# A change to a kernel

A Trainium2 kernel in Tile for eight cores. Each change is traced through the code before it is run; then its result is given, and at the end why.

## The inputs

From the reference program:

~~~python
kernel_name = 'mk_seq_postln_d1_jaxref_r4_1a6f00'
~~~

The reference program's inputs, by name, type and shape, before any split over the cores:

~~~text
L0_attn_hidden_states: bfloat16 [8, 512, 256]
L0_attn_Wq: bfloat16 [256, 256]
L0_attn_Wk: bfloat16 [256, 256]
L0_attn_fc1_w: bfloat16 [16, 1]
L0_attn_fc1_b: bfloat16 [16]
L0_attn_fc2_w: bfloat16 [256, 16]
L0_attn_fc2_b: bfloat16 [256]
L0_ffn_P_w: bfloat16 [64, 256]
L0_ffn_U1: bfloat16 [12, 64]
L0_ffn_U2: bfloat16 [12, 64]
L0_ffn_U3: bfloat16 [12, 64]
L0_ffn_W1: bfloat16 [12, 256, 256]
L0_ffn_W2: bfloat16 [12, 256, 256]
L0_ffn_b2: bfloat16 [12, 256]
~~~

## The kernel

This version passes the check below.

~~~python
import math
import ml_dtypes
import numpy as np
import concourse.bass as bass
import concourse.tile as tile
from concourse import mybir
from concourse.libnrt import (
    PhysicalAddress,
    get_dma_mask_from_physical,
    logical_to_physical_core_id,
)
BF = mybir.dt.bfloat16
F32 = mybir.dt.float32
U32 = mybir.dt.uint32
ALU = mybir.AluOpType
ACT = mybir.ActivationFunctionType
ET = mybir.EngineType
CORES = ("core_a", "core_b", "hbm")
NE = 12
KS = 3
ND = 32
def input_shard_spec():
    return {"L0_attn_hidden_states": (CORES, None, None)}
def _consts():
    bf = ml_dtypes.bfloat16
    p = np.arange(128)
    ident = np.eye(128, dtype=np.float32)
    cm = np.eye(256, dtype=np.float32) - 1.0 / 256.0
    cm = cm.reshape(2, 128, 256).transpose(1, 0, 2).reshape(128, 512)
    mask = np.where(p[None, :] > p[:, None], -1e30, 0.0).astype(np.float32)
    iota = np.tile(np.arange(NE, dtype=np.float32) / 64.0, (128, 2))
    mats = np.concatenate([ident, mask, cm, iota], axis=1).astype(bf)
    inv_freq = (np.float32(32.0) ** (-np.arange(0, 256, 2, dtype=np.float32) / np.float32(256))).astype(np.float32)
    ang = (np.arange(512, dtype=np.float32)[None, :] * inv_freq[:, None]).astype(np.float32)
    rope = np.concatenate([np.cos(ang), np.sin(ang)], axis=1).astype(bf)
    return mats, rope
def kernel(tc, ins, outs):
    nc = tc.nc
    out = outs[0]
    g = {k.replace("L0_attn_", "").replace("L0_ffn_", ""): v[(slice(None),) * len(v.shape)]
         for k, v in ins.items()}
    x = g["hidden_states"].flatten_outer_dims()
    mats_np, rope_np = _consts()
    mats_d = nc.inline_tensor(mats_np, name="mats")
    rope_d = nc.inline_tensor(rope_np, name="ropetab")
    with (
        tc.sbuf_pool(name="cst", bufs=1) as cst,
        tc.psum_pool(name="pmm", bufs=3) as pmm,
        tc.psum_pool(name="pacc", bufs=1) as pacc,
        tc.psum_pool(name="pwarm", bufs=1) as pwarm,
        tc.manual_schedule(),
    ):
        def sb(shape, dt, name):
            return cst.tile(shape, dt, name=name)
        def bank(name):
            return pmm.tile([128, 512], F32, name=name, tag="mm")
        def abank(k, name, shape=(128, 512), dt=F32):
            return pacc.tile(list(shape), dt, name=name, tag="a%d" % k)
        mm = nc.tensor.matmul
        xt = sb([128, 2, 512], BF, "xt")
        wqkt = sb([128, 2, 2, 256], BF, "wqkt")
        wt = [sb([128, 2, NE * 256], BF, "wt%d" % li) for li in range(2)]
        mats = sb([128, 792], BF, "mats_sb")
        rope = sb([128, 2, 512], BF, "rope_sb")
        wb = sb([128, 2, 17], BF, "wb")
        fc2n = sb([128, 2, 49], BF, "fc2n")
        u_sb = sb([36, 64], BF, "u_sb")
        pw = sb([64, 256], BF, "pw")
        b2 = sb([128, 256], BF, "b2sb")
        warm = sb([128, 512], BF, "warm")
        nc.vector.memset(warm[:], 0.0)
        nc.vector.memset(wb[:, 0], 0.0)
        nc.vector.memset(wb[:, 1], 1.0)
        nc.vector.memset(fc2n[:], 0.0)
        nc.vector.memset(b2[:], 0.0)
        nc.sync.dma_start_transpose(out=xt[:], in_=x[:, :])
        nc.sync.dma_start_transpose(out=wqkt[:, 0], in_=g["Wq"][:, :])
        nc.sync.dma_start_transpose(out=wqkt[:, 1], in_=g["Wk"][:, :])
        for li in range(2):
            w_flat = g["W%d" % (li + 1)].flatten_outer_dims()
            for r0 in range(0, NE * 256, 1536):
                nc.sync.dma_start_transpose(out=wt[li][:, :, r0:r0 + 1536], in_=w_flat[r0:r0 + 1536, :])
        with nc.allow_non_contiguous_dma(reason="tiny columns"):
            nc.scalar.dma_start(out=mats[:], in_=mats_d[:, :])
            for k in range(3):
                nc.scalar.dma_start(out=u_sb[k * 12:(k + 1) * 12, :], in_=g["U%d" % (k + 1)][:, :])
            nc.scalar.preload_act_table_set("natural_log_exp_and_others")
            nc.scalar.dma_start(out=rope[:], in_=rope_d[:, :].rearrange("p (a t) -> p a t", a=2))
            nc.gpsimd.dma_start(out=pw[:], in_=g["P_w"][:, :])
            nc.gpsimd.dma_start(out=fc2n[:, :, 0:16], in_=g["fc2_w"].rearrange("(c p) j -> p c j", p=128))
            nc.gpsimd.dma_start(
                out=fc2n[:, :, 16:17], in_=g["fc2_b"][:].rearrange("(c p o) -> p c o", p=128, o=1))
            nc.gpsimd.dma_start(out=wb[:, 0, 0:16], in_=g["fc1_w"].rearrange("j o -> o j").to_broadcast([128, 16]))
            nc.gpsimd.dma_start(out=wb[:, 1, 0:16], in_=g["fc1_b"][:].unsqueeze(0).to_broadcast([128, 16]))
            nc.gpsimd.dma_start(out=b2[24:36, :], in_=g["b2"][:, :])
        ident = mats[:, 0:128]
        maskn = mats[:, 128:256]
        cm = mats[:, 256:768].rearrange("p (c d) -> p c d", c=2)
        iota = mats[0:1, 768:792]
        ones1 = sb([128, 1], BF, "ones1")
        nc.vector.memset(ones1[:], 1.0)
        onesr = sb([128, 1], BF, "onesr")
        nc.vector.memset(onesr[:], 1.0)
        nc.vector.memset(onesr[0:ND, :], 0.0)
        ones256 = sb([128, 1], BF, "ones256")
        nc.vector.memset(ones256[:], 1.0 / 256.0)
        mhalf = sb([128, 4], F32, "mhalf")
        nc.vector.memset(mhalf[:], -0.5)
        lnc = sb([128, 3], F32, "lnc")
        nc.vector.memset(lnc[:, 0:1], 1e-5 * 2.0 ** -64)
        nc.vector.memset(lnc[:, 1:2], -32.0 * math.log(2.0))
        nc.vector.memset(lnc[:, 2:3], 32.0 * math.log(2.0))
        recv = [sb([128, 7, 256], BF, "recv%d" % i) for i in range(4)]
        wps = pwarm.tile([128, 512], F32, name="wps", tag="w")
        def busy(k, dst=None):
            dst = dst or wps
            for _ in range(k):
                mm(dst[:], lhsT=warm[:, 0:128], rhs=warm[:], start=True, stop=True)
        busy(9)
        pmean = sb([64, 1], F32, "pmean")
        pchi = sb([64, 256], BF, "pchi")
        pclo = sb([64, 256], BF, "pclo")
        nc.vector.reduce_sum(pmean[:], pw[:], axis=mybir.AxisListType.X)
        nc.vector.tensor_scalar_mul(pmean[:], pmean[:], 1.0 / 256.0)
        nc.vector.tensor_scalar(out=pchi[:], in0=pw[:], scalar1=pmean[:], scalar2=None, op0=ALU.subtract)
        nc.vector.scalar_tensor_tensor(out=pclo[:], in0=pw[:], scalar=pmean[:], in1=pchi[:],
                                       op0=ALU.subtract, op1=ALU.subtract)
        ut_ps = abank(0, "ut_ps", (128, 1024), BF)
        nc.tensor.transpose(ut_ps[0:64, 0:36], u_sb[:], mats[0:36, 0:36])
        ut = sb([64, 36], BF, "ut")
        nc.vector.tensor_copy(ut[:], ut_ps[0:64, 0:36])
        gps = abank(0, "g_ps")
        for c in range(2):
            for k, p_ in enumerate((pchi, pclo)):
                mm(gps[:, c * 36:(c + 1) * 36], lhsT=p_[:, c * 128:(c + 1) * 128], rhs=ut[:],
                   start=(c == 0 and k == 0), stop=(c == 1 and k == 1))
        ghi = sb([128, 2, 36], BF, "ghi")
        glo = sb([128, 2, 36], BF, "glo")
        gv = gps[:, 0:72].rearrange("p (c k) -> p c k", c=2)
        nc.vector.tensor_copy(ghi[:], gv)
        nc.vector.tensor_sub(glo[:], gv, ghi[:])
        nc.vector.tensor_copy(fc2n[:, :, 32:49], fc2n[:, :, 0:17])
        iotaf = sb([1, 24], F32, "iotaf")
        nc.vector.tensor_scalar_add(iotaf[:], iota, 512.0 - ND)
        GRP = ((0, 1), (1, 3))
        TS = [slice(i0 * 128, (i0 + T) * 128) for i0, T in GRP]
        NT = [T * 128 for _, T in GRP]
        rqk = sb([128, 2, 2, 512], BF, "rqk")
        o_sb = sb([128, 4], F32, "o_sb")
        qk = [sb([128, 2, 2, n], BF, "qk%d" % h) for h, n in enumerate(NT)]
        m1 = [sb([128, 4, n], BF, "m1%d" % h) for h, n in enumerate(NT)]
        m2 = [sb([128, 4, n], BF, "m2%d" % h) for h, n in enumerate(NT)]
        def qk_mm(h):
            n, ts = NT[h], TS[h]
            ps = None
            for oc in range(2):
                for a in range(2):
                    if h == 1:
                        ps = abank(3, "qk_ps") if oc + a == 0 else bank("qk_ps")
                    elif ps is None:
                        ps = abank(1, "qkA_ps")
                    k = 0 if h == 1 else oc * 2 + a
                    o = ps[:, k * n:(k + 1) * n]
                    for dc in range(2):
                        mm(o, lhsT=wqkt[:, a, dc, oc * 128:(oc + 1) * 128], rhs=xt[:, dc, ts],
                           start=(dc == 0), stop=(dc == 1))
                    if h == 1:
                        nc.scalar.copy(qk[h][:, oc, a], o)
            if h == 0:
                nc.scalar.copy(qk[h][:], ps[:].rearrange("p (b a t) -> p b a t", a=2, b=2))
        def rope_mul(h, b, k, eng):
            n, ts = NT[h], TS[h]
            s = slice(2 * b, 2 * b + 2)
            for m in ((m1, m2)[k],):
                eng.tensor_mul(m[h][:, s], qk[h][:, b], rope[:, k, ts].unsqueeze(1).to_broadcast([128, 2, n]))
        def rope_add(h):
            nc.vector.tensor_sub(rqk[:, 0, :, TS[h]], m1[h][:, 0:2], m2[h][:, 2:4])
            nc.vector.tensor_add(rqk[:, 1, :, TS[h]], m1[h][:, 2:4], m2[h][:, 0:2])
        def scores(i):
            ps = abank(3, "s_ps") if i == 3 else bank("s_ps")
            n = (i + 1) * 128
            for dh in range(2):
                mm(ps[:, 0:n], lhsT=rqk[:, dh, 0, i * 128:n], rhs=rqk[:, dh, 1, 0:n],
                   start=(dh == 0), stop=False)
            mm(ps[:, i * 128:n], lhsT=ident, rhs=maskn, start=False, stop=True)
            return ps
        def expsum(i, ps):
            n = (i + 1) * 128
            junk = cst.tile([128, 512], BF, name="junk", tag="junk", bufs=2)
            nc.scalar.activation(out=junk[:, 0:n], in_=ps[:, 0:n], func=ACT.Exp, scale=1.0 / 16.0,
                                 accum_out=o_sb[:, i:i + 1])
        qk_mm(0)
        qk_mm(1)
        V, P = nc.vector, nc.gpsimd
        for b in range(2):
            for k in range(2):
                rope_mul(0, b, k, V)
        rope_add(0)
        fps = abank(2, "f_ps")
        for c in range(2):
            mm(fps[0:49, 0:256], lhsT=fc2n[:, c, :], rhs=cm[:, c, :], start=(c == 0), stop=(c == 1))
        hps = abank(0, "h_ps")
        for c in range(2):
            for k, g_ in enumerate((ghi, glo)):
                mm(hps[0:49, 0:36], lhsT=fc2n[:, c, :], rhs=g_[:, c, :],
                   start=(c == 0 and k == 0), stop=(c == 1 and k == 1))
        s0 = scores(0)
        expsum(0, s0)
        busy(1)
        fhi = sb([49, 256], BF, "fhi")
        flo = sb([49, 256], BF, "flo")
        hhi = sb([49, 36], BF, "hhi")
        hlo = sb([49, 36], BF, "hlo")
        nc.scalar.copy(fhi[:], fps[0:49, 0:256])
        nc.vector.tensor_copy(hhi[:], hps[0:49, 0:36])
        nc.vector.tensor_sub(hlo[:], hps[0:49, 0:36], hhi[:])
        rope_mul(1, 0, 1, P)
        rope_mul(1, 0, 0, V)
        class R:
            pass
        rs_ = []
        uh = sb([128, 2, 512], BF, "uch")
        for h in range(2):
            r = R()
            T, n = GRP[h][1], NT[h]
            r.T, r.n, r.i0 = T, n, GRP[h][0]
            r.r32 = sb([128, T, 17], F32, "r32_%d" % h)
            r.rhl = sb([128, T, 49], BF, "rhl%d" % h)
            nc.gpsimd.memset(r.rhl[:], 0.0)
            r.rt = sb([49, n], BF, "rt%d" % h)
            r.sq = sb([128, 2, n], BF, "sq%d" % h)
            r.uh = uh[:, :, TS[h]]
            r.ve = sb([128, T], F32, "ve%d" % h)
            r.eps = sb([128, T], F32, "eps%d" % h)
            r.ln = sb([128, T], F32, "ln%d" % h)
            r.sc = sb([128, T, 3], F32, "sc%d" % h)
            r.rstd = r.sc[:, :, 0]
            G = 3 * T
            r.m8 = sb([128, G, 8], F32, "m8_%d" % h)
            r.dm = sb([128, G, 12], F32, "dm%d" % h)
            r.mk = sb([128, G, 12], BF, "mk%d" % h)
            r.ssum = sb([128, G], F32, "ssum%d" % h)
            r.cw = sb([128, T, 36], BF, "c_%d" % h)
            rs_.append(r)
        def z_x(h):
            r = rs_[h]
            r.zp = abank(1 + h, "z_ps%d" % h)
            for t in range(r.T):
                tk = slice((r.i0 + t) * 128, (r.i0 + t + 1) * 128)
                for c in range(2):
                    for k, g_ in enumerate((ghi, glo)):
                        mm(r.zp[:, t * 36:(t + 1) * 36], lhsT=xt[:, c, tk], rhs=g_[:, c, :],
                           start=(t == 0 and c == 0 and k == 0), stop=False)
        def uc_x(h):
            r = rs_[h]
            if h == 0:
                b = r.ucb = abank(0, "uc_ps0")
                r.uc = [b[:, 0:128], b[:, 128:256]]
            else:
                r.uc = [abank(k, "uc_ps%d" % (k + 1))[:, 0:r.n] for k in range(2)]
            for c in range(2):
                for dc in range(2):
                    mm(r.uc[c], lhsT=cm[:, dc, c * 128:(c + 1) * 128], rhs=xt[:, dc, TS[h]],
                       start=(dc == 0 and (h == 1 or c == 0)), stop=False)
        def hid(h, t):
            r = rs_[h]
            i = r.i0 + t
            nc.vector.scalar_tensor_tensor(out=r.r32[:, t], in0=wb[:, 0], scalar=o_sb[:, i:i + 1],
                                           in1=wb[:, 1], op0=ALU.mult, op1=ALU.add)
        def hid_hi(h):
            r = rs_[h]
            nc.vector.tensor_scalar_max(r.rhl[:, :, 0:17], r.r32[:], 0.0)
        def hid_lo(h):
            r = rs_[h]
            nc.vector.scalar_tensor_tensor(out=r.rhl[:, :, 32:49], in0=r.r32[:], scalar=0.0,
                                           in1=r.rhl[:, :, 0:17], op0=ALU.max, op1=ALU.subtract)
            r.tps = pmm.tile([128, 1024], BF, name="rt_ps", tag="mm")
            for t in range(r.T):
                nc.tensor.transpose(r.tps[0:49, t * 128:(t + 1) * 128], r.rhl[:, t], ident)
        def hid_copy(h):
            r = rs_[h]
            nc.scalar.copy(r.rt[:], r.tps[0:49, 0:r.n])
        def z_r(h):
            r = rs_[h]
            for k, h_ in enumerate((hhi, hlo)):
                for t in range(r.T):
                    mm(r.zp[:, t * 36:(t + 1) * 36], lhsT=r.rt[:, t * 128:(t + 1) * 128], rhs=h_[:],
                       start=False, stop=(k == 1 and t == r.T - 1))
        def uc_r(h):
            r = rs_[h]
            for c in range(2):
                cs = slice(c * 128, (c + 1) * 128)
                mm(r.uc[c], lhsT=fhi[:, cs], rhs=r.rt[:], start=False, stop=False)
                mm(r.uc[c], lhsT=flo[:, cs], rhs=r.rt[:], start=False, stop=(h == 1 or c == 1))
        def uc_copy(h):
            r = rs_[h]
            nc.scalar.copy(r.uh, r.ucb[:, 0:256].rearrange("p (c t) -> p c t", c=2))
            nc.scalar.activation(out=r.sq[:], in_=r.uh, func=ACT.Square)
        def uc_copy_act(h):
            r = rs_[h]
            for c in range(2):
                nc.scalar.copy(uh[:, c, TS[h]], r.uc[c])
        def square_dve(h):
            r = rs_[h]
            for c in range(2):
                nc.vector.tensor_mul(r.sq[:, c], uh[:, c, TS[h]], uh[:, c, TS[h]])
        def var(h):
            r = rs_[h]
            r.var = wps if h else abank(3, "var_ps")
            for t in range(r.T):
                for c in range(2):
                    mm(r.var[:, t:t + 1], lhsT=r.sq[:, c, t * 128:(t + 1) * 128], rhs=ones256[:],
                       start=(t == 0 and c == 0), stop=(t == r.T - 1 and c == 1))
        def rstd(h):
            r = rs_[h]
            if h == 1:
                nc.scalar.activation(out=r.ln[:], in_=r.var[:, 0:r.T], func=ACT.Ln, bias=lnc[:, 0:1],
                                     scale=2.0 ** -64)
                nc.scalar.activation(out=r.rstd, in_=r.ln[:], func=ACT.Exp, scale=-0.5, bias=lnc[:, 1:2])
                nc.scalar.activation(out=r.sc[:, :, 1:3], in_=r.ln[:].unsqueeze(2).to_broadcast([128, r.T, 2]),
                                     func=ACT.Exp, scale=0.5, bias=lnc[:, 2:3])
                return
            nc.vector.tensor_scalar_add(r.ve[:], r.var[:, 0:r.T], 1e-5)
            nc.gpsimd.tensor_tensor(out=r.rstd, in0=r.ve[:], in1=mhalf[:, 0:r.T], op=ALU.pow)
        def top3(h):
            r = rs_[h]
            G = 3 * r.T
            zv = r.zp[:, 0:36 * r.T].rearrange("p (s e) -> p s e", s=G)
            for s in range(G):
                nc.vector.max(out=r.m8[:, s, :], in_=r.zp[:, s * 12:(s + 1) * 12])
            nc.vector.tensor_tensor(out=r.mk[:], in0=zv, in1=r.m8[:, :, 2:3].to_broadcast([128, G, 12]),
                                    op=ALU.is_lt)
            nc.vector.tensor_sub(r.dm[:], zv, r.m8[:, :, 0:1].to_broadcast([128, G, 12]))
        def mask(h):
            r = rs_[h]
            nc.vector.scalar_tensor_tensor(out=r.dm[:], in0=r.mk[:], scalar=-1e30, in1=r.dm[:],
                                           op0=ALU.mult, op1=ALU.add)
        def scale_exp(h):
            r = rs_[h]
            if h == 0:
                nc.scalar.activation(out=r.dm[:], in_=r.dm[:], func=ACT.Exp, scale=r.sc[:, 0, 0:1])
                return
            dmt = r.dm[:].rearrange("p (t s) e -> p t (s e)", t=r.T)
            nc.vector.tensor_mul(dmt, dmt, r.rstd.unsqueeze(2).to_broadcast([128, r.T, 36]))
            nc.scalar.activation(out=r.dm[:], in_=r.dm[:], func=ACT.Exp)
        def std(h):
            r = rs_[h]
            nc.vector.tensor_mul(r.sc[:, :, 1:3], r.ve[:].unsqueeze(2).to_broadcast([128, r.T, 2]),
                                 r.sc[:, :, 0:1].to_broadcast([128, r.T, 2]))
            nc.vector.tensor_scalar_mul(r.eps[:], r.ve[:], 1e-5)
        def weights_steps(h):
            r = rs_[h]
            T = r.T
            sv = r.ssum[:].rearrange("p (t s) -> p t s", t=T)
            return [
                lambda: nc.vector.reduce_sum(r.ssum[:], r.dm[:], axis=mybir.AxisListType.X),
                lambda: nc.vector.reciprocal(r.ssum[:], r.ssum[:]),
                lambda: nc.vector.tensor_mul(sv, sv, r.sc[:]),
                lambda: nc.vector.tensor_mul(
                    r.cw[:].rearrange("p t (s e) -> p t s e", s=3),
                    r.dm[:].rearrange("p (t s) e -> p t s e", t=T),
                    sv.unsqueeze(3).to_broadcast([128, T, 3, 12])),
            ]
        key = sb([1, 24], F32, "key")
        k8 = sb([1, 2, 8], F32, "k8")
        pk = sb([1, 24], U32, "pk")
        def count():
            cps = bank("cnt_ps")
            for t in range(4):
                r, k = (rs_[1], 3 * (t - 1)) if t else (rs_[0], 0)
                mm(cps[0:1, 0:24], lhsT=(ones1 if t else onesr)[:],
                   rhs=r.mk[:, k:k + 2, :].rearrange("p s e -> p (s e)"), start=(t == 0), stop=(t == 3))
            return cps
        def rank_steps(cps):
            def idx_(k):
                return lambda: nc.vector.max_index(out=pk[:, k * KS:k * KS + 8], in_max=k8[:, k, :],
                                                   in_values=key[:, k * 12:(k + 1) * 12])
            def top_(k):
                return lambda: nc.vector.max(out=k8[:, k, :], in_=key[:, k * 12:(k + 1) * 12])
            return [
                lambda: nc.vector.tensor_sub(key[:], iotaf[:], cps[0:1, 0:24]),
                top_(0), top_(1), idx_(0), idx_(1),
                lambda: nc.vector.tensor_tensor(out=pk[:, 2 * KS:2 * KS + 1], in0=k8[:, 0, KS:KS + 1],
                                                in1=k8[:, 1, KS:KS + 1], op=ALU.max),
            ]
        why = "indices of the 12-wide maxima are below 12, and a count is at most 512 tokens"
        def load(n0, n1, engines, top):
            return nc.values_load_multi_w_load_instructions(
                pk[0:1, n0:n1], engines=engines, min_val=0, max_val=top,
                skip_runtime_bounds_check_because=why)[1]
        def cw_bcast(t, col):
            c = rs_[1].cw[:, t - 1, col] if t else rs_[0].cw[:, 0, col]
            return c.to_broadcast([128, 128])
        diag = [sb([ND, NE, ND], BF, "diag%d" % k) for k in range(2)]
        yTs = sb([128, 2, 512], BF, "yTs")
        nc.gpsimd.memset(yTs[:, :, ND:128], 0.0)
        onesD = sb([ND, 128], BF, "onesD")
        nc.gpsimd.memset(onesD[:], 1.0)
        def diagD():
            sh = [ND, NE, ND]
            for k, eng in enumerate((nc.vector, nc.gpsimd)):
                eng.tensor_mul(diag[k][:], rs_[0].cw[0:ND, 0, k * NE:(k + 1) * NE].unsqueeze(2).to_broadcast(sh),
                               mats[0:ND, 0:ND].unsqueeze(1).to_broadcast(sh))
        def cbD(k, dst, copy):
            ps = bank("cbD_ps")
            mm(ps[:, 0:NE * ND], lhsT=onesD[:], rhs=diag[k][:].rearrange("p e t -> p (e t)"),
               start=True, stop=True)
            copy(dst[:], ps[:, 0:NE * ND].rearrange("p (e t) -> p e t", e=NE))
        def one(c):
            return slice(c, c + 1)
        cT = sb([128, 512], BF, "cT")
        nc.gpsimd.memset(cT[:], 0.0)
        def scaled(dst, src, cb, eng=None):
            sh = list(dst.shape)
            (eng or nc.vector).tensor_mul(dst, src.unsqueeze(1).to_broadcast(sh), cb.unsqueeze(2).to_broadcast(sh))
        def ffn1(acc, t, xe, ks, experts, first, last):
            for k, e in zip(ks, experts):
                for hc in range(2):
                    for dc in range(2):
                        w0 = e * 256 + hc * 128
                        lhs = wt[0][:, dc, w0:w0 + 128] if isinstance(e, int) else wt[0][:, dc, bass.ds(w0, 128)]
                        mm(acc[:, hc, t], lhsT=lhs, rhs=xe(k, dc),
                           start=(k == first and dc == 0 and hc == 0), stop=(k == last and dc == 1 and hc == 1))
        def residual(t, first=True):
            for c in range(2):
                mm(y[t][:, c * 128:(c + 1) * 128], lhsT=uh[:, c, t * 128:(t + 1) * 128], rhs=ident,
                   start=(first and c == 0), stop=False)
        def bias(t):
            mm(y[t], lhsT=cT[:, t * 128:(t + 1) * 128], rhs=b2[:], start=False, stop=False)
        def ffn2(t, ii):
            for k, e in enumerate(ii):
                for hc in range(2):
                    mm(y[t], lhsT=he[:, k, hc, t * 128:(t + 1) * 128], rhs=wt[1][:, hc, bass.ds(e * 256, 256)],
                       start=False, stop=(k == KS - 1 and hc == 1))
        lns = {}
        yns = []
        for i in range(4):
            lns[i] = (sb([128, 6], F32, "st%d" % i), sb([128, 2], F32, "mv%d" % i), sb([128, 2], F32, "rs%d" % i))
            yns.append(sb([128, 256], BF, "yn%d" % i))
        def eps_(i):
            return rs_[1].eps[:, i - 1:i] if i else rs_[0].eps[:]
        def ln2_stats(i, y):
            st, mv, rs = lns[i]
            nc.vector.bn_stats(out=st[:], in_=y)
            nc.vector.bn_aggr(out=mv[:], in_=st[:])
        def ln2_pow(i):
            _, mv, rs = lns[i]
            nc.gpsimd.tensor_add(rs[:, 1:2], mv[:, 1:2], eps_(i))
            nc.gpsimd.tensor_tensor(out=rs[:, 0:1], in0=rs[:, 1:2], in1=mhalf[:, 0:1], op=ALU.pow)
        def ln2_sqrt(i):
            _, mv, rs = lns[i]
            nc.scalar.activation(out=rs[:, 0:1], in_=mv[:, 1:2], func=ACT.Sqrt, bias=eps_(i))
        def ln2_scale(i):
            _, mv, rs = lns[i]
            nc.vector.tensor_scalar(out=rs[:, 1:2], in0=mv[:, 0:1], scalar1=rs[:, 0:1], scalar2=-1.0,
                                    op0=ALU.mult, op1=ALU.mult)
        def ln2_out(i, y):
            rs = lns[i][2]
            nc.scalar.activation(out=yns[i][:], in_=y, func=ACT.Identity, scale=rs[:, 0:1], bias=rs[:, 1:2])
        def ln2_apply(i, y):
            _, mv, rs = lns[i]
            if i:
                nc.vector.reciprocal(rs[:, 0:1], rs[:, 0:1])
            nc.vector.tensor_scalar(out=yns[i][:], in0=y, scalar1=mv[:, 0:1], scalar2=rs[:, 0:1],
                                    op0=ALU.subtract, op1=ALU.mult)
        def exchange(yns):
            for arm in tc.SwitchCoreId([ET.Pool, ET.SP]):
                rank_ = arm.logical % 8
                base = arm.logical - rank_
                for i, yn in enumerate(yns):
                    rows = slice(i * 128, (i + 1) * 128)
                    if rank_ == 0:
                        nc.gpsimd.dma_start(out=out[0, rows, :], in_=yn[:])
                        cc.wait_entry_barrier(synchronizes=[recv[i][:]])
                        total = 0
                        for r in range(1, 8):
                            sp = logical_to_physical_core_id(base + r, arm.node_id_4)
                            total += get_dma_mask_from_physical(sp, arm.pa.phys).bit_count()
                        cc.wait_inc(cc.sems[i], total, acquire=[recv[i][:]])
                        nc.sync.dma_start(out=out[1:8, rows, :].rearrange("r p d -> p r d"), in_=recv[i][:])
                    else:
                        tp = logical_to_physical_core_id(base, arm.node_id_4)
                        pa = PhysicalAddress.from_phys(tp, node_id=arm.node_id_4)
                        cc.remote_dma(
                            recv[i][:, rank_ - 1, :], yn[:], remote_sem=cc.sems[i],
                            pid=pa.pnc, routing_id=pa.rid,
                            dma_engine_mask=get_dma_mask_from_physical(arm.pa.phys, tp))
        cbD1 = sb([128, NE, ND], BF, "cbD1")
        cbD2 = sb([128, NE, ND], BF, "cbD2")
        xeD = sb([128, NE, 2, ND], BF, "xeD")
        heD = sb([128, NE, 2, ND], BF, "heD")
        hTD = sb([128, 2, ND], BF, "hTD")
        cb1 = sb([128, KS + NE, 512], BF, "cb1")
        cb2 = sb([128, KS + NE, 512], BF, "cb2")
        xe = sb([128, KS + NE, 2, 512], BF, "xe")
        he = sb([128, KS + NE, 2, 512], BF, "he")
        hT = sb([128, 2, 512], BF, "hT")
        nc.gpsimd.memset(he[:, :, :, 0:ND], 0.0)
        z_x(0)
        uc_x(0)
        busy(3)
        hid(0, 0)
        rope_mul(1, 1, 0, V)
        hid_hi(0)
        hid_lo(0)
        hid_copy(0)
        rope_mul(1, 1, 1, V)
        nc.vector.tensor_sub(flo[:], fps[0:49, 0:256], fhi[:])
        z_x(1)
        z_r(0)
        uc_r(0)
        uc_copy(0)
        busy(2)
        rope_add(1)
        top3(0)
        mask(0)
        sps = [scores(1)]
        var(0)
        rstd(0)
        sps += [scores(2), scores(3)]
        expsum(1, sps[0])
        expsum(2, sps[1])
        scale_exp(0)
        expsum(3, sps[2])
        hid(1, 0)
        hid(1, 1)
        std(0)
        ws = weights_steps(0)
        for f in ws[:-1]:
            f()
        hid(1, 2)
        ws[-1]()
        uc_x(1)
        busy(1)
        hid_hi(1)
        hid_lo(1)
        diagD()
        hid_copy(1)
        cbD(0, cbD1, V.tensor_copy)
        cbD(1, cbD2, nc.scalar.copy)
        scaled(xeD[:], uh[:, :, 0:ND], cbD1[:], nc.gpsimd)
        accD = abank(2, "accD")[:, 0:2 * ND].rearrange("p (c t) -> p c t", c=2)
        def ffn1D(es):
            ffn1(accD, slice(0, ND), lambda k, dc: xeD[:, k, dc], es, es, 0, NE - 1)
        z_r(1)
        uc_r(1)
        r = rs_[1]
        for c in range(2):
            nc.scalar.activation(out=r.sq[:, c], in_=r.uc[c], func=ACT.Square)
        nc.scalar.copy(uh[:, 0, TS[1]], r.uc[0])
        busy(1)
        top3(1)
        var(1)
        cps = count()
        rstd(1)
        ffn1D(range(NE))
        rk = rank_steps(cps)
        mask(1)
        nc.vector.tensor_copy(uh[:, 1, TS[1]], r.uc[1])
        rk[0]()
        nc.vector.tensor_scalar(out=r.eps[:], in0=r.var[:, 0:r.T], scalar1=1e-5, scalar2=1e-5,
                                op0=ALU.add, op1=ALU.mult)
        scale_exp(1)
        for f in rk[1:-1]:
            f()
        y = [pwarm.tile([128, 512], F32, name="y0", tag="w")[:, 0:256], abank(3, "y1")[:, 0:256]]
        accs = [abank(1, "acc0"), None]
        nc.scalar.preload_act_table_set("gelu_and_others")
        coll = tc.collective(replica_groups=[list(range(8))], shared_outs=[r_[:] for r_ in recv], sems=4)
        with coll as cc:
            idx = load(0, 2 * KS, [ET.PE], NE - 1)
            idx, idx2 = idx[:KS], idx[KS:]
            SEG = [slice(ND, 256), slice(256, 512)]
            def tk(t):
                return slice(t * 128, (t + 1) * 128)
            def tx(t):
                return slice(ND, 128) if t == 0 else tk(t)
            def av(h):
                n = SEG[h].stop - SEG[h].start
                return accs[h][:, 0:2 * n].rearrange("p (c t) -> p c t", c=2)
            def gelu(h):
                nc.scalar.activation(out=hT[:, :, SEG[h]], in_=av(h), func=ACT.Gelu)
            def f1(h, k0, k1):
                t = SEG[h]
                ffn1(av(h), slice(0, t.stop - t.start), lambda k, dc: xe[:, k, dc, t], range(k0, k1), idx[k0:k1],
                     0, KS - 1)
            def cb_mm(ii, t, name):
                ps = bank(name)
                for k, i in enumerate(ii):
                    mm(ps[:, tk(k)], lhsT=cw_bcast(t, bass.ds(i, 1)), rhs=ident, start=True, stop=True)
                return ps
            def cb_copy(dst, t, ps):
                nc.scalar.copy(dst[:, 0:KS, tk(t)], ps[:, 0:KS * 128].rearrange("p (k t) -> p k t", k=KS))
            def xes(t, k0, k1):
                scaled(xe[:, k0:k1, :, t], uh[:, :, t], cb1[:, k0:k1, t])
            def hes(t, k0, k1, eng=None):
                scaled(he[:, k0:k1, :, t], hT[:, :, t], cb2[:, k0:k1, t], eng)
            def y_all(t, last):
                for c in range(2):
                    mm(y[t][:, tk(c)], lhsT=yTs[:, c, tk(t)], rhs=ident, start=False, stop=(last and c == 1))
            def first_stats():
                nc.vector.bn_stats(out=lns[0][0][:], in_=y[0])
                nc.vector.bn_aggr(out=lns[0][1][:], in_=lns[0][0][:])
            idx2w = [i + 12 for i in idx2]
            residual(0)
            residual(1)
            ps = [cb_mm(idx, 0, "cb1_ps")]
            ws = weights_steps(1)
            ws[0]()
            rk[-1]()
            for f in ws[1:]:
                f()
            ps += [cb_mm(idx, t, "cb1_ps") for t in range(1, 3)]
            more = load(2 * KS, 2 * KS + 1, [ET.PE, ET.Activation, ET.DVE], 1)[0]
            nc.scalar.activation(out=hTD[:], in_=accD, func=ACT.Gelu)
            scaled(heD[:], hTD[:], cbD2[:])
            cb_copy(cb1, 0, ps[0])
            xes(tx(0), 0, KS)
            cb_copy(cb1, 1, ps[1])
            xes(tx(1), 0, KS)
            cb_copy(cb1, 2, ps[2])
            xes(tx(2), 0, KS)
            yTp = abank(0, "yTp")
            for e in range(NE):
                for oc in range(2):
                    for hc in range(2):
                        w0 = e * 256 + oc * 128
                        mm(yTp[:, oc * ND:(oc + 1) * ND], lhsT=wt[1][:, hc, w0:w0 + 128], rhs=heD[:, e, hc],
                           start=(e == 0 and oc == 0 and hc == 0), stop=(e == NE - 1 and oc == 1 and hc == 1))
            cb_copy(cb1, 3, cb_mm(idx, 3, "cb1_ps"))
            cb_copy(cb2, 0, cb_mm(idx2w, 0, "cb2_ps"))
            f1(0, 0, KS)
            nc.vector.tensor_copy(yTs[:, :, 0:ND], yTp[:, 0:2 * ND].rearrange("p (c t) -> p c t", c=2))
            xes(tx(3), 0, KS)
            ctp = pmm.tile([128, 1024], BF, name="cT_ps", tag="mm")
            for t in range(4):
                nc.tensor.transpose(ctp[0:36, tk(t)], (rs_[1].cw[:, t - 1] if t else rs_[0].cw[:, 0]), ident)
            ps = [cb_mm(idx2w, t, "cb2_ps") for t in range(1, 3)]
            gelu(0)
            hes(tx(0), 0, KS)
            nc.scalar.copy(cT[0:36, :], ctp[0:36, 0:512])
            for t, p_ in enumerate(ps):
                cb_copy(cb2, t + 1, p_)
            hes(tx(1), 0, KS)
            accs[1] = abank(2, "acc1")
            f1(1, 0, KS)
            p_ = cb_mm(idx2w, 3, "cb2_ps")
            nc.vector.tensor_copy(cb2[:, 0:KS, tk(3)], p_[:, 0:KS * 128].rearrange("p (k t) -> p k t", k=KS))
            gelu(1)
            hes(tx(2), 0, KS)
            y_all(0, False)
            bias(0)
            ffn2(0, idx2)
            y.append(abank(1, "y2")[:, 0:256])
            y.append(abank(0, "y3")[:, 0:256])
            with tc.If(more < 1) as cmp:
                bias(1)
                ffn2(1, idx2)
                residual(2)
                nc.scalar.copy(lns[0][2][:, 1:2], mhalf[:, 0:1])
                first_stats()
            with cmp.Else():
                for e in range(NE):
                    for b_, dst in ((0, cb1), (12, cb2)):
                        ps = bank("cb_ps")
                        mm(ps[:], lhsT=mats[0:36, one(b_ + e)].to_broadcast([36, 128]), rhs=cT[0:36, :], start=True, stop=True)
                        nc.scalar.copy(dst[:, KS + e, :], ps[:])
                    xes(slice(0, 512), KS + e, KS + e + 1)
                hps_ = [bank("hs_ps"), accs[1]]
                for e in range(NE):
                    for hc in range(2):
                        for dc in range(2):
                            w0 = e * 256 + hc * 128
                            mm(hps_[hc][:], lhsT=wt[0][:, dc, w0:w0 + 128], rhs=xe[:, KS + e, dc, :],
                               start=(e == 0 and dc == 0), stop=(e == NE - 1 and dc == 1))
                for hc in range(2):
                    nc.scalar.activation(out=hT[:, hc, :], in_=hps_[hc][:], func=ACT.Gelu)
                for e in range(NE):
                    hes(slice(ND, 512), KS + e, KS + e + 1)
                nc.vector.memset(he[:, 0:KS, :, 256:384], 0.0)
                nc.vector.memset(cb2[:, 0:KS, 384:512], 0.0)
                ysp = [bank("ys_ps") for _ in range(2)]
                for e in range(NE):
                    for oc in range(2):
                        for hc in range(2):
                            w0 = e * 256 + oc * 128
                            mm(ysp[oc][:], lhsT=wt[1][:, hc, w0:w0 + 128], rhs=he[:, KS + e, hc, :],
                               start=(e == 0 and hc == 0), stop=(e == NE - 1 and hc == 1))
                for oc in range(2):
                    nc.scalar.copy(yTs[:, oc, ND:512], ysp[oc][:, ND:512])
                for t in range(2):
                    residual(t)
                    bias(t)
                    y_all(t, True)
                nc.vector.tensor_add(uh[:, :, 256:512], uh[:, :, 256:512], yTs[:, :, 256:512])
                residual(2)
                first_stats()
            def recip(i):
                nc.vector.reciprocal(lns[i][2][:, 0:1], lns[i][2][:, 0:1])
            def stats(i):
                nc.vector.bn_stats(out=lns[i][0][:], in_=y[i])
            def aggr(i):
                nc.vector.bn_aggr(out=lns[i][1][:], in_=lns[i][0][:])
            def apply_(i):
                nc.vector.tensor_scalar(out=yns[i][:], in0=y[i], scalar1=lns[i][1][:, 0:1],
                                        scalar2=lns[i][2][:, 0:1], op0=ALU.subtract, op1=ALU.mult)
            nc.scalar.preload_act_table_set("sqrt_and_others")
            bias(2)
            ffn2(2, idx2)
            hes(tx(3), 0, 1)
            for k in range(1, KS):
                hes(tx(3), k, k + 1, nc.gpsimd)
            ln2_sqrt(0)
            stats(1)
            recip(0)
            aggr(1)
            apply_(0)
            ln2_sqrt(1)
            residual(3)
            bias(3)
            ffn2(3, idx2)
            recip(1)
            ln2_scale(1)
            ln2_out(1, y[1])
            stats(2)
            aggr(2)
            ln2_sqrt(2)
            stats(3)
            recip(2)
            aggr(3)
            ln2_scale(2)
            ln2_sqrt(3)
            ln2_out(2, y[2])
            recip(3)
            apply_(3)
            exchange(yns)
~~~

## The check

Each version is built for the chip and then run in the instruction-level simulator with its race detector on. The run must end, and the outputs must be finite and agree with the reference within bounds. A version can fail by a data race, a semaphore race, a deadlock, NaN or inf, wrong values, a read of memory that it has not written, or a refusal by the build. The simulator fills memory that was never written with NaN and refuses most reads of bytes that still belong to an earlier tile. Tile gives a tile its slot at its first write; tiles of one tag take their slots in the order in which the code first writes them, while other ready work may be reordered; a deadlock over slots is found when the kernel is built. The race detector takes semaphore waits and drains, with what follows from them, as order. Queue order serves between TensorE's matmuls and transposes, except in the row-tile case below; on another engine it does not order a compute instruction's write after an earlier compute instruction's read, whatever the distance. It also counts as data races, when nothing orders them, two engines on one PSUM bank and 32-partition quadrant, reads included; two matmuls from different row tiles of one tiling mode into one bank and quadrant; and two Pool instructions in which different Q7 cores both read or both write the same 16 partitions, the cores being counted from each operand's start partition. A wait on an engine's compute instruction covers its earlier compute instructions. Most reads of SBUF or PSUM bytes last written under another tensor's name are refused, padding included.

## Change 1, to the kernel above

~~~diff
--- before.py
+++ after.py
@@ -584,8 +584,8 @@
                 t = SEG[h]
                 ffn1(av(h), slice(0, t.stop - t.start), lambda k, dc: xe[:, k, dc, t], range(k0, k1), idx[k0:k1],
                      0, KS - 1)
-            def cb_mm(ii, t, name):
-                ps = bank(name)
+            def cb_mm(ii, t, name, ps=None):
+                ps = ps or bank(name)
                 for k, i in enumerate(ii):
                     mm(ps[:, tk(k)], lhsT=cw_bcast(t, bass.ds(i, 1)), rhs=ident, start=True, stop=True)
                 return ps
@@ -644,20 +644,17 @@
             hes(tx(1), 0, KS)
             accs[1] = abank(2, "acc1")
             f1(1, 0, KS)
-            p_ = cb_mm(idx2w, 3, "cb2_ps")
-            nc.vector.tensor_copy(cb2[:, 0:KS, tk(3)], p_[:, 0:KS * 128].rearrange("p (k t) -> p k t", k=KS))
-            gelu(1)
-            hes(tx(2), 0, KS)
             y_all(0, False)
             bias(0)
             ffn2(0, idx2)
+            ps = cb_mm(idx2w, 3, "cb2_ps", abank(0, "cb2_ps3"))
             y.append(abank(1, "y2")[:, 0:256])
-            y.append(abank(0, "y3")[:, 0:256])
             with tc.If(more < 1) as cmp:
                 bias(1)
                 ffn2(1, idx2)
                 residual(2)
-                nc.scalar.copy(lns[0][2][:, 1:2], mhalf[:, 0:1])
+                gelu(1)
+                hes(tx(2), 0, KS)
                 first_stats()
             with cmp.Else():
                 for e in range(NE):
@@ -678,7 +675,7 @@
                 for e in range(NE):
                     hes(slice(ND, 512), KS + e, KS + e + 1)
                 nc.vector.memset(he[:, 0:KS, :, 256:384], 0.0)
-                nc.vector.memset(cb2[:, 0:KS, 384:512], 0.0)
+                nc.vector.memset(hT[:, :, 384:512], 0.0)
                 ysp = [bank("ys_ps") for _ in range(2)]
                 for e in range(NE):
                     for oc in range(2):
@@ -707,15 +704,16 @@
             nc.scalar.preload_act_table_set("sqrt_and_others")
             bias(2)
             ffn2(2, idx2)
-            hes(tx(3), 0, 1)
-            for k in range(1, KS):
-                hes(tx(3), k, k + 1, nc.gpsimd)
             ln2_sqrt(0)
+            cb_copy(cb2, 3, ps)
             stats(1)
             recip(0)
             aggr(1)
             apply_(0)
             ln2_sqrt(1)
+            for k in range(KS):
+                hes(tx(3), k, k + 1)
+            y.append(abank(0, "y3")[:, 0:256])
             residual(3)
             bias(3)
             ffn2(3, idx2)
~~~

### Trace

1. Inventory, in diff order.
- `cb_mm` gains `ps=None`, with `ps = ps or bank(name)`: tag "mm" (3 slots) or a tile handed in.
- After `f1(1, 0, KS)`: removed are the tile-3 `cb_mm` in tag "mm", its vector copy into `cb2[:, 0:KS, 384:512]`, `gelu(1)` and `hes(tx(2))`. Added after `ffn2(0, idx2)`: `ps = cb_mm(idx2w, 3, "cb2_ps", abank(0, "cb2_ps3"))`, tag a0. The append of `y3` (a0) moves down.
- If arm: loses the small scalar copy into `lns[0][2]`, gains `gelu(1)` and `hes(tx(2), 0, KS)`.
- Else arm: the memset of `cb2[:, 0:KS, 384:512]` becomes one of `hT[:, :, 384:512]`.
- Tail: the early `hes(tx(3))` calls (one vector, two Pool) go; `cb_copy(cb2, 3, ps)` comes after `ln2_sqrt(0)`; three vector `hes(tx(3))` and the `y3` append come before `residual(3)`.

2. The `cb_mm` argument. Other callers pass three arguments, so they still get `bank(name)`. For tile 3, `ps` is a `[128, 512]` F32 tile and the three matmuls fill columns 0:384, one 2 KiB bank. `tk(k)` gives 0:128, 128:256, 256:384. The truth value of a tile object is not printed; nothing here suggests it is false.

3. Tag a0 order. `yTp` is written by the dense ffn2 matmuls and read by the vector copy into `yTs`. Then comes `cb2_ps3`, then `y3`, first written in `residual(3)`. With one slot, each new tenant waits for the previous one's accessors. `y_all(0, False)` already needs `yTs`, so PE reaches `cb2_ps3` after the `yTp` reader. No cycle appears here.

4. The If arm. `gelu(1)` reads `acc1` (a2), written by `f1(1)` before the If, and writes `hT[:, :, 256:512]`. `hes(tx(2))` multiplies columns 256:384 by `cb2` tile 2, written earlier by `cb_copy(cb2, t + 1, p_)` with t=1. `ffn2(2)` after the If reads that `he`. The ScalarE table is still `gelu_and_others`; the sqrt preload comes after the arms. The removed scalar copy wrote `lns[0][2][:, 1:2]`; tile 0 goes through `apply_(0)`, which uses only column 0:1, so nothing loses an input. The arm keeps work on PE, ACT and DVE.

5. The Else arm. Without `gelu(1)`, `acc1` is overwritten through `hps_[1]` by a matmul with start, and `hT` is filled for all 512 columns. Twelve `hes(slice(ND, 512), KS + e, ...)` read it on vector before `memset(hT[:, :, 384:512], 0.0)`, a tracked write-after-read. Later `hes(tx(3))` would form 0 times finite `cb2`, so tile 3 gets its experts through `yTs` only. Tile 2 of `he` still gets zeros. This replacement is consistent.

6. Does `cb_copy(cb2, 3, ps)` in the tail get the tile of the new line? The name is bound in the body of `kernel`: `ps = cb_mm(idx2w, 3, "cb2_ps", abank(0, "cb2_ps3"))`. Both arms are ordinary Python `with` blocks, executed one after the other while tracing. In the Else arm, in the same scope, stands `ps = bank("cb_ps")`, inside the loops over e and over `((0, cb1), (12, cb2))`. Trip 1 (e=0, cb1) rebinds it; a middle trip (e=6, cb2) rebinds it; trip 24 (e=11, cb2) leaves it at the last `cb_ps` tile. No later line rebinds `ps`: `hps_` and `ysp` are other names, and helper functions have locals of their own. So the tail copy reads the 24th `cb_ps`, tag "mm", and not `cb2_ps3`. The tile `cb2_ps3` has no reader at all.

7. What does that read find? The 24th `cb_ps` is written only by the matmul in the Else arm. `more` is the fourth-largest key as an integer, where a key is an expert's selection count plus at most 11/64. When tokens past the first 32 use at most three experts per slot, it is 0 and the first arm runs. The whole layout (KS=3 plus a fallback over all experts) makes that arm the intended one, although the input's counts are not printed. On that arm no matmul writes the `cb_ps` tile. Its slot's bytes hold what an earlier "mm" tenant left, such as `cT_ps` or a `cb2_ps`. ScalarE then reads columns 0:384 of that bank under the name `cb_ps`; the check refuses bytes last written under another tensor's name.

8. Would the build stop before that? The extended life of the 24th `cb_ps` holds one of the three "mm" slots until after the If. In the Else arm three more tiles follow: `hs_ps`, then two `ys_ps`. Let `cb_ps` hold slot A. `hs_ps` takes B and is finished with when its Gelu reads it. That precedes the `he` products and hence the `ys_ps` matmuls. The first `ys_ps` takes C, the second can take B again. If slots come from whichever are free, no cycle. If they rotated strictly, the second `ys_ps` would need A, held by a read that comes after the block, and the build would report a deadlock. Slots are taken from a free pool, so the first reading is favoured, with some doubt left.

9. Remaining places. The tail `cb_copy` runs `nc.scalar.copy` under `sqrt_and_others`; the Trainium skill's page on ScalarE activation LUTs says copy is filler in every set, so the table is fine. `y[3]` is appended before `residual(3)`, `ffn2(3)` and `stats(3)`. The three `hes(tx(3))` are on vector with SBUF operands. `y` has indices 0 to 2 when the arms use them. No semaphore is touched by hand.

10. Weighing. The rebinding of `ps` in step 6 is certain at trace time. The intended arm then makes ScalarE read a PSUM tile that was not written on that path, whose bytes belong to an earlier tile. Had the Else arm run, `hT` zeros would hide the mistake, which is the small chance of a pass. Second comes a slot deadlock at build. Wrong values would follow only if the stale read were let through. The forecast is a refused read of another tile's bytes.

Verdict before the run: it reads memory that it has not written, or goes out of bounds (chance of passing: 4 in 100).

### Result

The version read memory that it had not written, or went out of bounds.

~~~text
concourse.bass_interp.WorkerFailure: Worker process crashed during simulation: 1 (exit code 1), 2 (exit code 1), 3 (exit code 1), 4 (exit code 1), 5 (exit code 1), 6 (exit code 1), 7 (exit code 1), 8 (exit code 1)
Worker 1 raised RuntimeError: Attempt to read data for psum tensor cb_ps_799 (id: 65) accessed memory that's potentially conflicting with
- cb2_ps_668 (line 56, id: 38)
(The other workers' errors are in this exception's `raised`, and on stderr.)
~~~

## Why change 1 failed

Another version passed the same check. Against the failing version:

~~~diff
--- before.py
+++ after.py
@@ -647,7 +647,7 @@
             y_all(0, False)
             bias(0)
             ffn2(0, idx2)
-            ps = cb_mm(idx2w, 3, "cb2_ps", abank(0, "cb2_ps3"))
+            ps3 = cb_mm(idx2w, 3, "cb2_ps", abank(0, "cb2_ps3"))
             y.append(abank(1, "y2")[:, 0:256])
             with tc.If(more < 1) as cmp:
                 bias(1)
@@ -705,7 +705,7 @@
             bias(2)
             ffn2(2, idx2)
             ln2_sqrt(0)
-            cb_copy(cb2, 3, ps)
+            cb_copy(cb2, 3, ps3)
             stats(1)
             recip(0)
             aggr(1)
~~~

Change 1 computes the tile-3 weights early, `ps = cb_mm(idx2w, 3, "cb2_ps", abank(0, "cb2_ps3"))`, and reads them after the If with `cb_copy(cb2, 3, ps)`. In between, the Else block, traced in the same Python scope, runs `ps = bank("cb_ps")` 24 times (12 experts, two tables). The tail copy therefore names the last `cb_ps`, and nothing reads the `cb2_ps3` tile.

The message says that a read of `cb_ps_799` met bytes of `cb2_ps_668`. Only the tail copy reads a `cb_ps` outside the Else arm. So, likely, the first arm ran, no matmul wrote that tile, and its "mm" slot still held an earlier `cb2_ps`. The refusal of bytes last written under another tensor's name is the checker's rule, shown in the message; the rebinding is plain from the code.

Both hunks of the repair are needed: one names the result `ps3`, the other copies `ps3`. That cures the fault.

A chip has no such name check (not run). On that arm it would copy an old bank into `cb2[:, 0:KS, 384:512]`, and `hes(tx(3), k, k + 1)` would scale tile 3 by another tile's weights: wrong output.

In the earlier passing kernel `p_` was copied on the line after its `cb_mm`, ahead of the If.

The trace in hindsight. The forecast was right. Step 6 decided it: it follows `ps` through 24 rebindings to the tail copy. Step 7 gives the mechanism and names a `cb2_ps` as possible earlier tenant; the message confirms it.

Step 10's remark that `hT` zeros would hide the mistake in the Else arm agrees with the code, but the run did not test it: all eight workers failed. 

Step 7 rested on a guess about the input's counts; the refusal of the unwritten `cb_ps` bears out that the first arm ran. Step 8's doubt is settled for this version: it was built and reached simulation, so no slot deadlock was found at build.

To carry over. When a change moves a tile's read past later Python blocks, search the span, both arms of an If included, for another assignment to the same variable, since both arms are traced in one scope.
